# A change to a kernel

A Trainium2 kernel in Tile. Each change is traced through the code before it is run; then its result is given, and at the end why.

## The inputs

From the reference program:

~~~python
kernel_name = 'mk_conv_attn_hybrid_d2_conv_nhwc128_90e233'
def setup_inputs(seed: int = 0):
    np.random.seed(seed)
    _w = jnp.asarray
    def _rec_inputs():
        import jax
        import jax.numpy as jnp
        _gk = jax.random.key(seed)
        x = -0.0005207 + 1.001 * jax.random.normal(jax.random.fold_in(_gk, 1), (4, 32, 128, 128), jnp.float32)
        return x
    x = _rec_inputs()
    def _L0_conv_setup():
        import jax, jax.numpy as jnp
        import numpy as np
        R = 2
        key = jax.random.key(seed)
        k1, k2 = jax.random.split(key)
        x = jax.random.normal(k1, (4, 32, 128, 128), dtype=jnp.float32)
        gamma = jax.random.normal(k2, (1,), dtype=jnp.float32)
        return {'x': x, 'gamma': gamma}
    _L0_conv_all = _L0_conv_setup()
    _L0_conv_in = {k: v for k, v in _L0_conv_all.items() if k in ('gamma', )}
    del _L0_conv_all
    def _L1_attn_setup():
        import jax, jax.numpy as jnp
        import numpy as np
        B, N, D = (8, 8192, 128)
        H, KQ = (8, 64)
        key = jax.random.key(seed)
        k1, k2, k3, k4 = jax.random.split(key, 4)
        std = 0.02
        x = jax.random.normal(k1, (B, N, D), dtype=jnp.float32)
        Wk = jax.random.normal(k2, (H, KQ, D), dtype=jnp.float32) * std
        Wq = jax.random.normal(k3, (H, KQ, D), dtype=jnp.float32) * std
        Wv = jax.random.normal(k4, (H, D, D), dtype=jnp.float32) * std
        return {'x': x, 'Wk': Wk, 'Wq': Wq, 'Wv': Wv}
    _L1_attn_all = _L1_attn_setup()
    _L1_attn_in = {k: v for k, v in _L1_attn_all.items() if k in ('Wk', 'Wq', 'Wv', )}
    del _L1_attn_all
    def _L1_ffn_setup():
        import jax, jax.numpy as jnp
        import numpy as np
        B, N, D, C, E, K = (8, 8192, 128, 128, 8, 2)
        key = jax.random.key(seed)
        k0, k1, k2 = jax.random.split(key, 3)
        x = jax.random.normal(k0, (B, N, D), dtype=jnp.float32)
        router_w = jax.random.normal(k1, (D, E), dtype=jnp.float32) * 0.05
        router_b = jnp.zeros((E,), dtype=jnp.float32)
        expert_w = jax.random.normal(k2, (E, D, C), dtype=jnp.float32) * (1.0 / np.sqrt(D))
        expert_b = jnp.zeros((E, C), dtype=jnp.float32)
        return {'x': x, 'router_w': router_w, 'router_b': router_b, 'expert_w': expert_w, 'expert_b': expert_b}
    _L1_ffn_all = _L1_ffn_setup()
    _L1_ffn_in = {k: v for k, v in _L1_ffn_all.items() if k in ('router_w', 'router_b', 'expert_w', 'expert_b', )}
    del _L1_ffn_all
    return {
        "x": x,
        "L0_conv_gamma": _L0_conv_in["gamma"],
        "L1_attn_Wk": _L1_attn_in["Wk"],
        "L1_attn_Wq": _L1_attn_in["Wq"],
        "L1_attn_Wv": _L1_attn_in["Wv"],
        "L1_ffn_router_w": _L1_ffn_in["router_w"],
        "L1_ffn_router_b": _L1_ffn_in["router_b"],
        "L1_ffn_expert_w": _L1_ffn_in["expert_w"],
        "L1_ffn_expert_b": _L1_ffn_in["expert_b"],
    }
~~~

## The kernel

This version passes the check below.

~~~python
from contextlib import ExitStack
from itertools import chain
import concourse.bass as bass
import concourse.tile as tile
from concourse import mybir
from concourse.bass import ts
from concourse.masks import make_identity
from concourse._compat import with_exitstack
F32 = mybir.dt.float32
AF = mybir.ActivationFunctionType
ALU = mybir.AluOpType
AX = mybir.AxisListType
PSUM = bass.MemoryType.PSUM
@with_exitstack
def kernel_body(
    ctx: ExitStack,
    tc: tile.TileContext,
    x: bass.AP,
    gamma: bass.AP,
    wk: bass.AP,
    wq: bass.AP,
    wv: bass.AP,
    router_w: bass.AP,
    router_b: bass.AP,
    expert_w: bass.AP,
    expert_b: bass.AP,
    out: bass.AP,
):
    nc = tc.nc
    P = 128
    B, C, H, W = x.shape
    N = (H // 2) * (W // 2)
    NB = N // P
    CH = 512
    NCH = N // CH
    NJ = CH // P
    HW2 = W // 2
    KT = 32
    S = 32
    NH, KQ, D = wk.shape
    E = router_w.shape[1]
    const = ctx.enter_context(tc.tile_pool(name="const", bufs=1))
    xin = ctx.enter_context(tc.tile_pool(name="xin", bufs=2))
    qpool = ctx.enter_context(tc.tile_pool(name="qpool", bufs=5))
    npool = ctx.enter_context(tc.tile_pool(name="npool", bufs=11))
    big1 = ctx.enter_context(tc.tile_pool(name="big1", bufs=1))
    opool = ctx.enter_context(tc.tile_pool(name="opool", bufs=NCH + 2))
    ppool = ctx.enter_context(tc.tile_pool(name="ppool", bufs=5))
    fpool = ctx.enter_context(tc.tile_pool(name="fpool", bufs=2))
    gpool = ctx.enter_context(tc.tile_pool(name="gpool", bufs=3))
    work = ctx.enter_context(tc.tile_pool(name="work", bufs=2))
    stat = ctx.enter_context(tc.tile_pool(name="stat", bufs=2))
    ps_e = ctx.enter_context(tc.tile_pool(name="ps_e", bufs=2, space=PSUM))
    ps_o = ctx.enter_context(tc.tile_pool(name="ps_o", bufs=1, space=PSUM))
    ps_g = ctx.enter_context(tc.tile_pool(name="ps_g", bufs=1, space=PSUM))
    ps_t = ctx.enter_context(tc.tile_pool(name="ps_t", bufs=2, space=PSUM))
    ps_y = ctx.enter_context(tc.tile_pool(name="ps_y", bufs=2, space=PSUM))
    def psum_t(name):
        return ps_t.tile([P, CH], F32, tag="pt", name=name)
    ident = const.tile([P, P], F32, tag="ident", name="ident")
    make_identity(nc, ident)
    neg_half = const.tile([P, 1], F32, tag="neg_half", name="neg_half")
    nc.gpsimd.memset(neg_half, -0.5)
    ones = const.tile([P, 1], F32, tag="ones", name="ones")
    nc.gpsimd.memset(ones, 1.0)
    rank = const.tile([P, 1, E], F32, tag="rank", name="rank")
    for e in range(E):
        nc.gpsimd.memset(rank[:, :, e : e + 1], float(E - e))
    gam = const.tile([P, 1], F32, tag="gam", name="gam")
    rw_sb = const.tile([P, E], F32, tag="rw", name="rw_sb")
    rb_sb = const.tile([P, 1, E], F32, tag="rb", name="rb_sb")
    ew_sb = const.tile([P, E, D], F32, tag="ew", name="ew_sb")
    eb_sb = const.tile([E, D], F32, tag="eb", name="eb_sb")
    at_sb = const.tile([P, NH, D], F32, tag="at", name="at_sb")
    wvT = const.tile([P, NH * D], F32, tag="wvT", name="wvT")
    def pow_neg_half(dst, src):
        nc.gpsimd.tensor_tensor(dst, src, neg_half.to_broadcast(list(src.shape)), ALU.pow)
    def load_weights():
        nc.scalar.dma_start(gam, gamma.partition_broadcast(P))
        nc.scalar.dma_start(rb_sb[:, 0, :], router_b.partition_broadcast(P))
        nc.scalar.dma_start(rw_sb, router_w)
        nc.scalar.dma_start(eb_sb, expert_b)
        nc.scalar.dma_start(ew_sb, expert_w.rearrange("e d c -> d e c"))
    def setup_weights():
        raw = big1.tile([P, 3, NH, D], F32, tag="xn", name="raw_w")
        wk_sb, wq_sb, wv_sb = raw[:KQ, 0], raw[:KQ, 1], raw[:, 2]
        nc.scalar.dma_start(wk_sb, wk.rearrange("h k d -> k h d"))
        nc.scalar.dma_start(wq_sb, wq.rearrange("h k d -> k h d"))
        nc.scalar.dma_start(wv_sb, wv.rearrange("h e d -> e h d"))
        yield
        for g in range(NH // 4):
            pa = psum_t(f"pa_{g}")
            pv = psum_t(f"pv_{g}")
            for j in range(4):
                h = 4 * g + j
                nc.tensor.matmul(pa[:, ts(j, D)], wk_sb[:, h, :], wq_sb[:, h, :], start=True, stop=True)
                nc.tensor.transpose(pv[:, ts(j, D)], wv_sb[:, h, :], ident)
            nc.vector.tensor_copy(at_sb[:, 4 * g : 4 * g + 4, :], pa.rearrange("p (h d) -> p h d", d=D))
            nc.vector.tensor_copy(wvT[:, ts(g, CH)], pv)
            yield
    def tokens(ap, b):
        return ap[b].rearrange("c (s k r) w -> s r c k w", s=2, r=2)
    def load_tokens(dst, b, k0, nk):
        src = tokens(x, b)
        for s in range(2):
            for r1 in range(2):
                p0 = s * 64 + r1 * 32
                nc.sync.dma_start(dst[p0 : p0 + 32], src[s, r1, :, k0 : k0 + nk, :])
    def prep(b, kc, st):
        xx = xin.tile([P, 8, HW2, 2], F32, tag="xx", name=f"xx_{b}_{kc}")
        load_tokens(xx.rearrange("p k w r -> p k (w r)"), b, 8 * kc, 8)
        qT = qpool.tile([P, 2, NJ, P], F32, tag="qT", name=f"qT_{b}_{kc}")
        st.setdefault("qT", {})[2 * kc] = qT[:, 0]
        st["qT"][2 * kc + 1] = qT[:, 1]
        yield
        for g in range(2):
            pt = psum_t(f"ptq_{b}_{kc}_{g}")
            for jj in range(2):
                for r2 in range(2):
                    k = 4 * g + 2 * jj
                    nc.tensor.transpose(
                        pt[:, ts(2 * jj + r2, P)], xx[:, k : k + 2, :, r2].rearrange("p k w -> p (k w)"), ident
                    )
            nc.vector.tensor_copy(
                qT[:, :, 2 * g : 2 * g + 2, :].rearrange("p s j (r c) -> p (j r) s c", c=64),
                pt.rearrange("p (m s c) -> p m s c", s=2, c=64),
            )
            yield
        ss = stat.tile([P, 2 * NJ], F32, tag="ss", name=f"ss_{b}_{kc}")
        for s in range(2):
            sq = work.tile([P, NJ, P], F32, tag="sq", name=f"sq_{b}_{kc}_{s}", bufs=1)
            nc.vector.tensor_tensor(sq, qT[:, s], qT[:, s], ALU.mult)
            nc.vector.tensor_reduce(ss[:, ts(s, NJ)], sq, AX.X, ALU.add)
            yield
        rn = stat.tile([P, 2 * NJ, 1], F32, tag="rn", name=f"rn_{b}_{kc}")
        pow_neg_half(rn[:, :, 0], ss)
        yield
        for s in range(2):
            qs = work.tile([P, NJ, P], F32, tag="qs", name=f"qs_{b}_{kc}_{s}", bufs=2)
            nc.vector.tensor_tensor(qs, qT[:, s], rn[:, ts(s, NJ)].to_broadcast([P, NJ, P]), ALU.mult)
            pt = psum_t(f"ptn_{b}_{kc}_{s}")
            for j in range(NJ):
                nc.tensor.transpose(pt[:, ts(j, P)], qs[:, j, :], ident)
            qn = npool.tile([P, CH], F32, tag="qn", name=f"qn_{b}_{2 * kc + s}")
            nc.scalar.activation(qn, pt, AF.Copy)
            st.setdefault("qn", {})[2 * kc + s] = qn
            yield
    late = []
    def transposed_share(b, st, i, jc, G):
        pg = ps_g.tile([P, CH], F32, tag="pg", name=f"pg_{b}_{i}_{jc}")
        for ib in range(NJ):
            nc.tensor.matmul(
                pg, st["qT"][i][:, ib, :], G[:, ib].rearrange("p a j -> p (a j)"),
                start=(ib == 0), stop=(ib == NJ - 1),
            )
            if ib == NJ - 1:
                o = st["o"][jc].rearrange("p (j a c) -> p a j c", a=4, c=S)
                nc.vector.tensor_tensor(o, o, pg.rearrange("p (a j c) -> p a j c", a=4, c=S), ALU.add)
            yield
    def attend(b, st):
        qT, qn = st.setdefault("qT", {}), st.setdefault("qn", {})
        st["sums"] = sums = stat.tile([P, NB, NCH + 1], F32, tag="sums", name=f"sums_{b}")
        nc.gpsimd.memset(sums, 0.0)
        st["o"] = []
        for i in range(NCH):
            po = ps_o.tile([P, CH], F32, tag="po", name=f"po_{b}_{i}")
            pend = None
            col = None
            def values(pend, i=i, po=po):
                pr, t = pend
                nc.tensor.matmul(po, qT[t // NJ][:, t % NJ, :], pr, start=(t == 0), stop=(t == NJ * (i + 1) - 1))
            for jc in range(i + 1):
                off = jc < i
                if off:
                    F = fpool.tile([P, CH // S, NJ, S], F32, tag="F", name=f"F_{b}_{i}_{jc}")
                for j in range(NJ):
                    t = NJ * jc + j
                    pe = ps_e.tile([P, CH], F32, tag="pe", name=f"pe_{b}_{i}_{t}")
                    nc.tensor.matmul(pe, qn[jc][:, ts(j, P)], qn[i], start=True, stop=True)
                    pr = ppool.tile([P, CH], F32, tag="pr", name=f"pr_{b}_{i}_{t}")
                    nc.scalar.activation(pr, pe, AF.Exp, accum_out=sums[:, t, i : i + 1])
                    if pend is not None:
                        values(pend)
                    if off:
                        nc.vector.transpose(F[:, :, j, :], pr)
                        if t == 0:
                            col = work.tile([P, CH], F32, tag="col", name=f"col_{b}_{i}")
                        if t == 1:
                            nc.gpsimd.tensor_tensor(col, pend[0], pr, ALU.add)
                        elif t > 1:
                            nc.gpsimd.tensor_tensor(col, col, pr, ALU.add)
                    pend = (pr, t)
                    if late:
                        if next(late[0], "done") == "done":
                            late.pop(0)
                    yield
                if off:
                    G = gpool.tile([P, NJ, 4, P], F32, tag="G", name=f"G_{b}_{i}_{jc}")
                    blocks = F.rearrange("p (ib q) j c -> p q ib (j c)", q=4)
                    for a in range(4):
                        for q in range(4):
                            nc.sync.dma_start(G[ts(q, S), :, a, :], blocks[ts(a, S), q])
                    late.append(transposed_share(b, st, i, jc, G))
            values(pend)
            o = opool.tile([P, CH], F32, tag="o", name=f"o_{b}_{i}")
            nc.vector.tensor_copy(o, po)
            st["o"].append(o)
            if i > 0:
                pc = psum_t(f"pc_{b}_{i}")
                for j in range(NJ):
                    nc.tensor.matmul(pc[:, j : j + 1], col[:, ts(j, P)], ones, start=True, stop=True)
                nc.vector.tensor_copy(sums[:, ts(i, NJ), NCH], pc[:, :NJ])
    def finish_late():
        while late:
            for _ in late.pop(0):
                pass
    def close_attention(b, st):
        T = big1.tile([P, KT, D], F32, tag="T", name=f"T_{b}")
        st["T"] = T
        load_tokens(T, b, 0, KT)
        yield
        den = stat.tile([P, NB], F32, tag="den", name=f"den_{b}")
        nc.vector.tensor_reduce(den, st["sums"], AX.X, ALU.add)
        rd = stat.tile([P, NB], F32, tag="rd", name=f"rd_{b}")
        nc.vector.reciprocal(rd, den)
        nc.vector.tensor_scalar(rd, rd, gam, None, ALU.mult)
        yield
        for kc in range(NCH // 2):
            df = work.tile([P, 8, HW2, 2], F32, tag="df", name=f"df_{b}_{kc}", bufs=1)
            for s in range(2):
                ch = 2 * kc + s
                pb = psum_t(f"pbd_{b}_{ch}")
                for j in range(NJ):
                    blk = NJ * ch + j
                    nc.tensor.transpose(pb[:, ts(j, P)], rd[:, blk : blk + 1].to_broadcast([P, P]), ident)
                o = st["o"][ch]
                for r2 in range(2):
                    rows = slice(r2 * 64, r2 * 64 + 64)
                    nc.vector.tensor_tensor(
                        df[s * 64 : s * 64 + 64, :, :, r2],
                        o[rows].rearrange("p (k w) -> p k w", w=HW2),
                        pb[rows].rearrange("p (k w) -> p k w", w=HW2),
                        ALU.mult,
                    )
                yield
            tk = T[:, ts(kc, 8), :]
            nc.vector.tensor_tensor(tk, tk, df.rearrange("p k w r -> p k (w r)"), ALU.add)
            yield
    def norm_stats(T, nm):
        mv = stat.tile([P, KT, 2], F32, tag="mv", name=f"mv_{nm}")
        for g in range(KT // 8):
            bs = stat.tile([P, 8, 6], F32, tag="bs", name=f"bs_{nm}_{g}")
            for j in range(8):
                nc.vector.bn_stats(bs[:, j, :], T[:, 8 * g + j, :])
                nc.vector.bn_aggr(mv[:, 8 * g + j, :], bs[:, j, :])
            yield
        ve = stat.tile([P, KT], F32, tag="ve", name=f"ve_{nm}")
        nc.vector.tensor_scalar(ve, mv[:, :, 1], 1e-5, None, ALU.add)
        rs = stat.tile([P, KT], F32, tag="rs", name=f"rs_{nm}")
        pow_neg_half(rs, ve)
        return mv, rs
    def normalise(dst, T, k, mv, rs):
        nc.vector.tensor_scalar(dst, T[:, k, :], mv[:, k, 0:1], rs[:, k : k + 1], ALU.subtract, ALU.mult)
    def linear_attention(b, st):
        T = st["T"]
        mv, rs = yield from norm_stats(T, f"a{b}")
        xn = big1.tile([P, KT, D], F32, tag="xn", name=f"xn_{b}")
        pg = psum_t(f"pg_{b}")
        for g in range(KT // 4):
            for k in range(4 * g, 4 * g + 4):
                normalise(xn[:, k, :], T, k, mv, rs)
            for k in range(4 * g, 4 * g + 4):
                nc.tensor.matmul(pg[:, :D], xn[:, k, :], xn[:, k, :], start=(k == 0), stop=(k == KT - 1))
            yield
        gram = work.tile([P, D], F32, tag="gram", name=f"gram_{b}", bufs=1)
        nc.vector.tensor_copy(gram, pg[:, :D])
        yield
        gv = work.tile([P, NH, D], F32, tag="gv", name=f"gv_{b}", bufs=1)
        for g in range(NH // 4):
            py = ps_y.tile([P, CH], F32, tag="py", name=f"pgv_{b}_{g}")
            nc.tensor.matmul(py, gram, wvT[:, ts(g, CH)], start=True, stop=True)
            nc.vector.tensor_copy(gv[:, ts(g, 4), :], py.rearrange("p (h e) -> p h e", e=D))
            yield
        pm = psum_t(f"pm_{b}")
        for h in range(NH):
            nc.tensor.matmul(pm[:, :D], at_sb[:, h, :], gv[:, h, :], start=(h == 0), stop=(h == NH - 1))
        mat = work.tile([P, D], F32, tag="mat", name=f"mat_{b}", bufs=1)
        nc.vector.tensor_copy(mat, pm[:, :D])
        yield
        for g in range(KT // 4):
            pt = psum_t(f"ptx_{b}_{g}")
            for j in range(4):
                nc.tensor.transpose(pt[:, ts(j, P)], xn[:, 4 * g + j, :], ident)
            xnT = work.tile([P, CH], F32, tag="grp", name=f"xnT_{b}_{g}", bufs=3)
            nc.scalar.activation(xnT, pt, AF.Copy)
            yield
            pa = psum_t(f"pat_{b}_{g}")
            for j in range(4):
                nc.tensor.matmul(pa[:, ts(j, D)], xnT[:, ts(j, P)], mat, start=True, stop=True)
            tg = T[:, ts(g, 4), :]
            nc.vector.tensor_tensor(tg, tg, pa.rearrange("p (j d) -> p j d", d=D), ALU.add)
            yield
    def route(b, lg):
        sh = [P, KT, E]
        def wide(nm):
            return stat.tile(sh, F32, tag=nm, name=f"{nm}_{b}", bufs=1)
        def narrow(nm):
            return stat.tile([P, KT, 1], F32, tag=nm, name=f"{nm}_{b}", bufs=1)
        def top(nm, v):
            m, ms = narrow(f"m{nm}"), narrow(f"ms{nm}")
            oh = wide(f"oh{nm}")
            nc.vector.tensor_reduce(m, v, AX.X, ALU.max)
            nc.vector.tensor_tensor(oh, v, m.to_broadcast(sh), ALU.is_equal)
            nc.vector.tensor_tensor(oh, oh, rank.to_broadcast(sh), ALU.mult)
            nc.vector.tensor_reduce(ms, oh, AX.X, ALU.max)
            nc.vector.tensor_tensor(oh, oh, ms.to_broadcast(sh), ALU.is_equal)
            return m, oh
        mx, sm, dn = narrow("mx"), narrow("sm"), narrow("dn")
        pr, p2 = wide("prob"), lg
        nc.vector.tensor_reduce(mx, lg, AX.X, ALU.max)
        nc.vector.tensor_tensor(pr, lg, mx.to_broadcast(sh), ALU.subtract)
        nc.scalar.activation(pr, pr, AF.Exp)
        yield
        nc.vector.tensor_reduce(sm, pr, AX.X, ALU.add)
        nc.vector.reciprocal(sm, sm)
        nc.vector.tensor_tensor(pr, pr, sm.to_broadcast(sh), ALU.mult)
        m1, oh1 = top("1", pr)
        yield
        nc.vector.scalar_tensor_tensor(p2, oh1, -2.0, pr, ALU.mult, ALU.add)
        m2, oh2 = top("2", p2)
        yield
        nc.vector.tensor_tensor(dn, m1, m2, ALU.add)
        nc.vector.reciprocal(dn, dn)
        nc.vector.tensor_tensor(m1, m1, dn, ALU.mult)
        nc.vector.tensor_tensor(m2, m2, dn, ALU.mult)
        nc.vector.tensor_tensor(oh1, oh1, m1.to_broadcast(sh), ALU.mult)
        nc.vector.tensor_tensor(oh2, oh2, m2.to_broadcast(sh), ALU.mult)
        gate = stat.tile(sh, F32, tag="gate", name=f"gate_{b}")
        nc.vector.tensor_tensor(gate, oh1, oh2, ALU.add)
        yield
        return gate
    def experts(b, st):
        T = st["T"]
        mv, rs = yield from norm_stats(T, f"f{b}")
        xT = big1.tile([P, KT, P], F32, tag="xn", name=f"xT_{b}")
        lg = stat.tile([P, KT, E], F32, tag="lg", name=f"lg_{b}", bufs=1)
        for g in range(KT // 4):
            xg = work.tile([P, 4, D], F32, tag="grp", name=f"xg_{b}_{g}", bufs=3)
            for j in range(4):
                normalise(xg[:, j, :], T, 4 * g + j, mv, rs)
            pt = psum_t(f"ptf_{b}_{g}")
            for j in range(4):
                nc.tensor.transpose(pt[:, ts(j, P)], xg[:, j, :], ident)
            nc.scalar.activation(xT[:, ts(g, 4), :], pt.rearrange("p (j t) -> p j t", t=P), AF.Copy)
            yield
            pl = psum_t(f"pl_{b}_{g}")
            for j in range(4):
                nc.tensor.matmul(pl[:, ts(j, E)], xT[:, 4 * g + j, :], rw_sb, start=True, stop=True)
            nc.vector.tensor_tensor(
                lg[:, ts(g, 4), :],
                pl[:, : 4 * E].rearrange("p (j e) -> p j e", e=E),
                rb_sb.to_broadcast([P, 4, E]),
                ALU.add,
            )
            yield
        gate = yield from route(b, lg)
        dst = tokens(out, b)
        for g in range(KT // 4):
            pt = psum_t(f"ptg_{b}_{g}")
            for j in range(4):
                nc.tensor.transpose(pt[:E, ts(j, P)], gate[:, 4 * g + j, :], ident)
            gT = work.tile([E, CH], F32, tag="gT", name=f"gT_{b}_{g}", bufs=1)
            nc.vector.tensor_copy(gT, pt[:E, :])
            yield
            pb = psum_t(f"pbe_{b}_{g}")
            for j in range(4):
                nc.tensor.matmul(pb[:, ts(j, D)], gT[:, ts(j, P)], eb_sb, start=True, stop=True)
            acc = work.tile([P, 4, D], F32, tag="acc", name=f"acc_{b}_{g}", bufs=2)
            nc.vector.tensor_tensor(acc, T[:, ts(g, 4), :], pb.rearrange("p (j c) -> p j c", c=D), ALU.add)
            yield
            for j in range(4):
                k = 4 * g + j
                for half in range(E // 4):
                    py = ps_y.tile([P, CH], F32, tag="py", name=f"py_{b}_{k}_{half}")
                    nc.tensor.matmul(py, xT[:, k, :], ew_sb[:, ts(half, 4), :], start=True, stop=True)
                    for i in range(4):
                        e = 4 * half + i
                        nc.vector.scalar_tensor_tensor(
                            acc[:, j, :], py[:, ts(i, D)], gate[:, k, e : e + 1], acc[:, j, :], ALU.mult, ALU.add
                        )
                    yield
            for s in range(2):
                for r1 in range(2):
                    p0 = s * 64 + r1 * 32
                    nc.sync.dma_start(dst[s, r1, :, ts(g, 4), :], acc[p0 : p0 + 32])
    states = [{} for _ in range(B)]
    STEPS = NJ * NCH * (NCH + 1) // 2
    LAST = STEPS - NJ * NCH
    SIDE = 150
    first = prep(0, 0, states[0])
    next(first)
    load_weights()
    for _ in first:
        pass
    for b in range(B):
        streams = []
        if b == 0:
            for kc, begin, end in ((1, 0, 8), (2, 10, 26), (3, 30, 60)):
                streams.append((prep(0, kc, states[0]), begin, end, 9))
            streams.append((setup_weights(), 60, 70, 3))
        else:
            p = states[b - 1]
            work_left = chain(close_attention(b - 1, p), linear_attention(b - 1, p), experts(b - 1, p))
            streams.append((work_left, 4, 138, SIDE))
        if b + 1 < B:
            for kc, at in enumerate((96, 121, 128, 134)):
                streams.append((prep(b + 1, kc, states[b + 1]), at, at + 9, 9))
        done = [0] * len(streams)
        for t, _ in enumerate(attend(b, states[b])):
            for n, (steps, begin, end, count) in enumerate(streams):
                while t >= begin and done[n] * (end - begin) < (t + 1 - begin) * count:
                    next(steps, None)
                    done[n] += 1
        for steps, *_ in streams:
            for _ in steps:
                pass
    finish_late()
    last = states[B - 1]
    for _ in chain(close_attention(B - 1, last), linear_attention(B - 1, last), experts(B - 1, last)):
        pass
_INS = [
    "x",
    "L0_conv_gamma",
    "L1_attn_Wk",
    "L1_attn_Wq",
    "L1_attn_Wv",
    "L1_ffn_router_w",
    "L1_ffn_router_b",
    "L1_ffn_expert_w",
    "L1_ffn_expert_b",
]
_OUTS = [((4, 32, 128, 128), "float32")]
def kernel(**inputs):
    import numpy as _np
    import concourse.bacc as _bacc
    import concourse.tile as _tile
    from concourse import mybir as _mybir
    from concourse.bass_utils import run_bass_kernel_spmd as _run
    nc = _bacc.Bacc("TRN2", target_bir_lowering=False, num_devices=1)
    arrays, args = {}, []
    for name in _INS:
        a = _np.ascontiguousarray(inputs[name])
        arrays[f"in_{name}_dram"] = a
        args.append(nc.dram_tensor(f"in_{name}_dram", a.shape, _mybir.dt.from_np(a.dtype), kind="ExternalInput").ap())
    for i, (shape, dtype) in enumerate(_OUTS):
        dt = _mybir.dt.from_np(_np.dtype(dtype))
        args.append(nc.dram_tensor(f"out_{i}_dram", shape, dt, kind="ExternalOutput").ap())
    with _tile.TileContext(nc) as tc:
        kernel_body(tc, *args)
    r = _run(nc, [arrays], core_ids=[0])
    got = tuple(r.results[0][f"out_{i}_dram"] for i in range(len(_OUTS)))
    return got[0]
~~~

## The check

Each version is built for the chip and then run in the instruction-level simulator with its race detector on. The run must end, and the outputs must be finite and agree with the reference within bounds. A version can fail by a data race, a semaphore race, a deadlock, NaN or inf, wrong values, a read of memory that it has not written, or a refusal by the build. The simulator fills memory that was never written with NaN and refuses most reads of bytes that still belong to an earlier tile. Tile gives a tile its slot at its first write; tiles of one tag take their slots in the order in which the code first writes them, while other ready work may be reordered; a deadlock over slots is found when the kernel is built.

## Change 1, to the kernel above

~~~diff
--- before.py
+++ after.py
@@ -61,8 +61,6 @@
     make_identity(nc, ident)
     neg_half = const.tile([P, 1], F32, tag="neg_half", name="neg_half")
     nc.gpsimd.memset(neg_half, -0.5)
-    ones = const.tile([P, 1], F32, tag="ones", name="ones")
-    nc.gpsimd.memset(ones, 1.0)
     rank = const.tile([P, 1, E], F32, tag="rank", name="rank")
     for e in range(E):
         nc.gpsimd.memset(rank[:, :, e : e + 1], float(E - e))
@@ -146,6 +144,8 @@
             st.setdefault("qn", {})[2 * kc + s] = qn
             yield
     late = []
+    clock = [0]
+    LAG = 4
     def transposed_share(b, st, i, jc, G):
         pg = ps_g.tile([P, CH], F32, tag="pg", name=f"pg_{b}_{i}_{jc}")
         for ib in range(NJ):
@@ -153,19 +153,22 @@
                 pg, st["qT"][i][:, ib, :], G[:, ib].rearrange("p a j -> p (a j)"),
                 start=(ib == 0), stop=(ib == NJ - 1),
             )
+            junk = work.tile([P, CH], F32, tag="junk", name=f"junk_{b}_{i}_{jc}_{ib}")
+            nc.scalar.activation(
+                junk, G[:, ib].rearrange("p a j -> p (a j)"), AF.Copy,
+                accum_out=st["sums"][:, NJ * i + ib, jc : jc + 1],
+            )
             if ib == NJ - 1:
                 o = st["o"][jc].rearrange("p (j a c) -> p a j c", a=4, c=S)
                 nc.vector.tensor_tensor(o, o, pg.rearrange("p (a j c) -> p a j c", a=4, c=S), ALU.add)
-            yield
+            yield "done" if ib == NJ - 1 else None
     def attend(b, st):
         qT, qn = st.setdefault("qT", {}), st.setdefault("qn", {})
-        st["sums"] = sums = stat.tile([P, NB, NCH + 1], F32, tag="sums", name=f"sums_{b}")
-        nc.gpsimd.memset(sums, 0.0)
+        st["sums"] = sums = stat.tile([P, NB, NCH], F32, tag="sums", name=f"sums_{b}")
         st["o"] = []
         for i in range(NCH):
             po = ps_o.tile([P, CH], F32, tag="po", name=f"po_{b}_{i}")
             pend = None
-            col = None
             def values(pend, i=i, po=po):
                 pr, t = pend
                 nc.tensor.matmul(po, qT[t // NJ][:, t % NJ, :], pr, start=(t == 0), stop=(t == NJ * (i + 1) - 1))
@@ -183,15 +186,10 @@
                         values(pend)
                     if off:
                         nc.vector.transpose(F[:, :, j, :], pr)
-                        if t == 0:
-                            col = work.tile([P, CH], F32, tag="col", name=f"col_{b}_{i}")
-                        if t == 1:
-                            nc.gpsimd.tensor_tensor(col, pend[0], pr, ALU.add)
-                        elif t > 1:
-                            nc.gpsimd.tensor_tensor(col, col, pr, ALU.add)
                     pend = (pr, t)
-                    if late:
-                        if next(late[0], "done") == "done":
+                    clock[0] += 1
+                    if late and late[0][0] <= clock[0]:
+                        if next(late[0][1], "done") == "done":
                             late.pop(0)
                     yield
                 if off:
@@ -200,19 +198,14 @@
                     for a in range(4):
                         for q in range(4):
                             nc.sync.dma_start(G[ts(q, S), :, a, :], blocks[ts(a, S), q])
-                    late.append(transposed_share(b, st, i, jc, G))
+                    late.append((clock[0] + LAG, transposed_share(b, st, i, jc, G)))
             values(pend)
             o = opool.tile([P, CH], F32, tag="o", name=f"o_{b}_{i}")
             nc.vector.tensor_copy(o, po)
             st["o"].append(o)
-            if i > 0:
-                pc = psum_t(f"pc_{b}_{i}")
-                for j in range(NJ):
-                    nc.tensor.matmul(pc[:, j : j + 1], col[:, ts(j, P)], ones, start=True, stop=True)
-                nc.vector.tensor_copy(sums[:, ts(i, NJ), NCH], pc[:, :NJ])
     def finish_late():
         while late:
-            for _ in late.pop(0):
+            for _ in late.pop(0)[1]:
                 pass
     def close_attention(b, st):
         T = big1.tile([P, KT, D], F32, tag="T", name=f"T_{b}")
@@ -411,7 +404,7 @@
         else:
             p = states[b - 1]
             work_left = chain(close_attention(b - 1, p), linear_attention(b - 1, p), experts(b - 1, p))
-            streams.append((work_left, 4, 138, SIDE))
+            streams.append((work_left, 9, 138, SIDE))
         if b + 1 < B:
             for kc, at in enumerate((96, 121, 128, 134)):
                 streams.append((prep(b + 1, kc, states[b + 1]), at, at + 9, 9))
~~~

### Trace

1. The diff, hunk by hunk.
 - `ones` and its memset are removed from `const`.
 - `clock = [0]` and `LAG = 4` are added.
 - `transposed_share` gains a `junk` tile (`work` pool, 2 slots, [128, 512] fp32). It also gains a ScalarE Copy of `G[:, ib]` whose `accum_out` goes to `sums[:, NJ*i+ib, jc]`, and the fourth yield now gives `"done"`.
 - `sums` shrinks from [P, 32, 9] to [P, 32, 8], and its memset is removed.
 - `col` and its GpSimd adds are removed. The pop from `late` is now gated by a clock value.
 - `late` holds pairs, and the `pc` column-sum matmuls and their copy into column 8 are removed.
 - `finish_late` unpacks `[1]`.
 - The `work_left` stream begins at t=9 instead of t=4.

2. Removed names. `ones` was read only in the `pc` matmul, which is gone. `col` was read only there and in its own adds. Column `NCH` of `sums` was written only by the removed memset and the removed copy. `close_attention` reads `st["sums"]` whole with `AX.X`, so it follows the new shape. `pend[0]` was also read by the GpSimd add, while `values(pend)` still unpacks the pair. No dangling name remains.

3. With no memset, is each of the 32×8 entries of `sums` written before `tensor_reduce(den, st["sums"], ...)`? NB = 4096/128 = 32 and NCH = 8.
 - `attend` writes `sums[:, t, i]` for t = 4·jc+j with jc ≤ i. For i=0 that is rows 0..3 of column 0, for i=3 rows 0..15 of column 3, and for i=7 rows 0..31 of column 7. Every entry whose column is at least row//4 is covered.
 - The new write takes rows 4i..4i+3, column jc, for jc < i. For i=1 that is rows 4..7 of column 0, and for i=7 rows 28..31 of columns 0..6. This is the strict remainder.
 The two sets are disjoint and their union is 256 entries, so no stale entry reaches the reduce provided all shares run first.

4. Does an `accum_out` add to what memory held, so that the memset mattered? The Trainium skill, on the ScalarE activation tables, says the accumulator output adds results along the free dimension into the engine's own accumulator. The destination receives that sum. Memory content is not described as an operand. The memset served the lower triangle, which nothing wrote then.

5. Is the new sum the right one? `pr` for (i, t) has tokens of block t of chunk jc on partitions and the 512 tokens of chunk i along the free axis.
 - `nc.vector.transpose(F[:, :, j, :], pr)` transposes 32×32 blocks. F[32a+c, block, j, s] then holds column 32·block+c of chunk i and row 32a+s of block j.
 - `blocks` splits block = 4·ib+q, and the DMA puts partitions 32a.. of group q into partitions 32q.. of `G[:, :, a, :]`. So G partition 32q+c, block ib, is token 128·ib+32q+c of chunk i, and its 4×128 free values run over a (4), j (4) and s (32), which are all 512 tokens of chunk jc.
 The row sum of `G[:, ib]` is thus the share of chunk jc in the denominator of token block 4i+ib. The target `sums[:, NJ*i+ib, jc]` matches. The old `col` path gave the same total over all jc < i, so `den` is the same up to rounding.

6. Operands of the added instruction. Input `G[:, ib]` is [128, 4, 128] contiguous, flattened to 512. The output `junk` is [128, 512] in SBUF, and `accum_out` is [128, 1] fp32 in SBUF. ScalarE reads and writes SBUF, and the existing Exp uses the same `accum_out` form. Copy is one of the filler functions every table set contains. Nothing reads `junk`, which just rotates its two slots on ScalarE.

7. Space. `junk` takes 2×2 KiB and `col` gave up 2×2 KiB in the same pool. `sums` shrinks and `ones` goes, so the total does not grow. PSUM pools are unchanged.

8. The clock by hand. An off-diagonal group ends at clock c and is appended with threshold c+4.
 - Calls occur at c+4, c+5, c+6 and c+7. The fourth yields `"done"` and pops, after both the activation and the add into `o`.
 - The next entry is appended at c+4 with threshold c+8, so it starts at c+8. One entry is served per four steps, with no growing backlog.
 - Does popping at the fourth yield lose code? Nothing follows that yield inside the loop, since ib = NJ-1 is the last trip.

9. Batch end. For i=7 the steps are t=112..143. The group jc=6 ends at t=139, and its entry is due at t=143, where ib=0 runs. The remaining ib=1, 2, 3 run at t=0, 1, 2 of the next batch. `close_attention(b-1)` starts at t=9, where `done*129 < 150` holds for done 0 and 1, so two steps run and the second reads `sums`. That is seven steps after the last share, so the reads of `sums` and of `o` are traced after the writes. For the last batch `finish_late()` runs before `close_attention(B-1, last)`, and `late.pop(0)[1]` is a generator, so the `for` loop exhausts it whatever it yields.

10. The old begin of 4 is replaced by 9. Do slots of `o` now run short? `opool` has 10. During batch b, o_b_0 and o_b_1 take the two spare slots, after t=3 and t=11. o_b_2 is written on the resume for t=24. By t=23 the stream has taken 18 steps (15·150/129 = 17.4). `close_attention` needs 2+4·3 = 14 steps, so all reads of the old `o` tiles are already traced. No cycle arises there.

11. G slots: 3. G is filled at c, c+4, c+8 and c+12. The first one's last readers are at c+7, and the fourth fill comes at c+12 in code order. F is freed by the DMAs issued immediately. The ScalarE Copy at c+4 waits on DMAs that depend on DVE transposes of `pr` tiles produced by earlier ScalarE Exps. The chain points only backwards.

12. `qT` lifetime. The late shares of i=7 read `st["qT"][7]`, in the fourth qT tile, up to t=2 of the next batch. Batch b+1's four tiles take the fifth slot and then those of qT_b_0, qT_b_1 and qT_b_2. The fourth tile's slot is wanted only at t=96 of batch b+1. `ps_g` has one slot: a `pg` is read by the add at c+7 and the next is first written at c+8.

13. `sums` has two slots, and sums_b is now first written by ScalarE. sums_{b-2} was last read in batch b-1. Writes to `sums` come from ScalarE alone, and the one reader is on VectorE, which Tile orders by semaphore. `T` and `xn` in `big1` have one slot each. The stream still reaches 150 steps by 138 and any remainder is drained before the next batch, so the previous T is finished before a new one is loaded.

14. Weighing. No fault was found. The riskiest new access is the unmemset `sums` read by `tensor_reduce(den, st["sums"], AX.X, ALU.add)`. It is closed by `accum_out=st["sums"][:, NJ * i + ib, jc : jc + 1]`, with the shares ending at t=2 before the begin at 9. A small doubt remains over Copy with `accum_out` in the builder. The forecast is a pass.

Verdict before the run: it passes the check (chance of passing: 92 in 100).

### Result

The version passed the check. It also gave the right result on a Trainium2 chip.

## Why change 1 passed

A near version was refused by the build:

~~~text
ValueError: Not enough space for pool "stat" with 12.875 kb per partition, max_allocated=0 in MemoryType.SB. There was 11.6875 kb per partition left
  Pool allocated at kernel.py:52
  line 450, in kernel: kernel_body(tc, *args)
~~~

From that version to this one:

~~~diff
--- before.py
+++ after.py
@@ -145,4 +145,6 @@
             yield
     late = []
+    clock = [0]
+    LAG = 4
     def transposed_share(b, st, i, jc, G):
         pg = ps_g.tile([P, CH], F32, tag="pg", name=f"pg_{b}_{i}_{jc}")
@@ -155,14 +157,13 @@
             nc.scalar.activation(
                 junk, G[:, ib].rearrange("p a j -> p (a j)"), AF.Copy,
-                accum_out=st["sums"][:, NJ * i + ib, NCH + jc : NCH + jc + 1],
+                accum_out=st["sums"][:, NJ * i + ib, jc : jc + 1],
             )
             if ib == NJ - 1:
                 o = st["o"][jc].rearrange("p (j a c) -> p a j c", a=4, c=S)
                 nc.vector.tensor_tensor(o, o, pg.rearrange("p (a j c) -> p a j c", a=4, c=S), ALU.add)
-            yield
+            yield "done" if ib == NJ - 1 else None
     def attend(b, st):
         qT, qn = st.setdefault("qT", {}), st.setdefault("qn", {})
-        st["sums"] = sums = stat.tile([P, NB, 2 * NCH], F32, tag="sums", name=f"sums_{b}")
-        nc.gpsimd.memset(sums, 0.0)
+        st["sums"] = sums = stat.tile([P, NB, NCH], F32, tag="sums", name=f"sums_{b}")
         st["o"] = []
         for i in range(NCH):
@@ -187,6 +188,7 @@
                         nc.vector.transpose(F[:, :, j, :], pr)
                     pend = (pr, t)
-                    if late:
-                        if next(late[0], "done") == "done":
+                    clock[0] += 1
+                    if late and late[0][0] <= clock[0]:
+                        if next(late[0][1], "done") == "done":
                             late.pop(0)
                     yield
@@ -197,5 +199,5 @@
                         for q in range(4):
                             nc.sync.dma_start(G[ts(q, S), :, a, :], blocks[ts(a, S), q])
-                    late.append(transposed_share(b, st, i, jc, G))
+                    late.append((clock[0] + LAG, transposed_share(b, st, i, jc, G)))
             values(pend)
             o = opool.tile([P, CH], F32, tag="o", name=f"o_{b}_{i}")
@@ -204,5 +206,5 @@
     def finish_late():
         while late:
-            for _ in late.pop(0):
+            for _ in late.pop(0)[1]:
                 pass
     def close_attention(b, st):
@@ -403,5 +405,5 @@
             p = states[b - 1]
             work_left = chain(close_attention(b - 1, p), linear_attention(b - 1, p), experts(b - 1, p))
-            streams.append((work_left, 4, 138, SIDE))
+            streams.append((work_left, 9, 138, SIDE))
         if b + 1 < B:
             for kc, at in enumerate((96, 121, 128, 134)):
~~~

The tight place between these two versions is SBUF. The near version declares `sums` as `[P, NB, 2 * NCH]`: 32·16·4 = 2048 bytes per partition, and 4096 over the two slots of `stat`. The build message says that pool needs 12.875 kb with 11.6875 kb left. This version declares `[P, NB, NCH]`: 1024 bytes a slot, 2048 in all. That brings `stat` to 10.875 kb, 0.8125 kb under what was left; the pools opened before it are unchanged between the two. The limit comes from the message, the sizes from the code.

The smaller tile is sound only because both writers share it without overlap. Exp writes rows 4·jc+j, column i, for jc ≤ i. The share writes rows 4·i+ib, column jc, for jc < i, through `accum_out=st["sums"][:, NJ * i + ib, jc : jc + 1]`. Together they fill all 32·8 = 256 entries once, so dropping the memset leaves nothing unwritten.

Every share must be traced before `tensor_reduce(den, st["sums"], AX.X, ALU.add)`. The last share of a batch ends at t=2 of the next, and the stream starts at t=9. The last batch runs `finish_late()` first.

The trace in hindsight. The forecast was right. Step 3 decided it: the two writers of `sums` are disjoint and cover all 256 entries. Step 9 added that the last share is traced before the reduce. Step 7 reached the space result by comparison with the passing kernel only (2×2 KiB for `junk` against 2×2 KiB for `col`, smaller `sums`); that suffices, though it did not show how narrow the room is. The pass settles step 14's doubt that the builder accepts Copy with `accum_out`; the chip result also agrees with step 4's reading that the destination receives the sum without the memset.

To carry over. When a change adds a second writer to a statistics tile and drops its memset, list the entries each writer fills, check that together they cover what the reduce reads, and multiply the tile's new size by the slots of its tag.
